# A change to a kernel

A Trainium2 kernel in raw Bass. Each change is traced through the code before it is run; then its result is given, and at the end why.

## The inputs

The reference program's inputs, by name, type and shape:

~~~text
x: float32 [16, 128, 256]
ctx_1024: float32 [16, 128, 128]
fside_BxSx2_0: float32 [16, 128, 2]
L0_xattn_Wq: float32 [256, 256]
L0_xattn_Wkv: float32 [128, 512]
L0_xattn_Wout: float32 [256, 256]
L0_xattn_bout: float32 [256]
L0_ffn_gate_w: float32 [32, 256]
L0_ffn_w_gate_up: float32 [32, 256, 352]
L0_ffn_w_down: float32 [32, 176, 256]
L0_ffn_ws_gate_up: float32 [256, 704]
L0_ffn_ws_down: float32 [352, 256]
~~~

## The kernel

This version passes the check below. Parts that the changes do not touch are left out, as marked.

~~~python
from contextlib import ExitStack
import numpy as np
import concourse.bass as bass
from concourse import mybir
ALU = mybir.AluOpType
ACT = mybir.ActivationFunctionType
AX = mybir.AxisListType
F32 = mybir.dt.float32
F16 = mybir.dt.float16
U32 = mybir.dt.uint32
P = 128
NB, D, DC = 16, 256, 128
NH, HD = 32, 8
QUADS, SLOT = NH // 4, 32
DK = D // P
MAXROW = 3 * HD
SCALE = float(1.0 / np.sqrt(np.float32(HD)))
EPS = 1e-5
TWO_PI = 6.283185
BIG = 12582912.0
NE, INNER, TOPK, CAP = 32, 176, 6, 48
GROUPS, TOPG = 8, 3
SHARED = 2 * INNER
ROUTE_SCALE = 16.0
RESIDENT, LOT = 20, 2
IH = INNER // 2
T = NB * P
NPAIR, LANE = NE // 2, 64
COUNT_ACT = 4
class Batch:
    def __init__(self, half, par):
        self.half, self.par = half + par // 2, par % 2
        self.n = 2 * self.half + self.par
    def __add__(self, k):
        return Batch(self.half, self.par + k) if k >= 0 or self.par + k >= 0 else Batch(self.half - 1, self.par + k + 2)
def at_least(eng, sem, count):
    if not isinstance(count, int) or count > 0:
        eng.wait_ge(sem, count)
def build(nc, x, ctx_in, pos, wq, wkv, wout, bout, gate_w, w_gu, w_dn, ws_gu, ws_dn, out):
    with ExitStack() as es:
        def keep(name, shape, dt=F32):
            return es.enter_context(nc.sbuf_tensor(name, shape, dt))
        def sem(name):
            return es.enter_context(nc.semaphore(name))
        X = keep("X", [P, NB, D])
        identf = keep("identf", [P, P])
        st2 = keep("st2", [P, NB, 6])
        ring = Ring(nc, keep, sem, w_gu, w_dn)
        attention(nc, sem, X, identf, st2, ring, x, ctx_in, pos, wq, wkv, wout, bout)
        mixture(nc, sem, X, identf, st2, ring, gate_w, ws_gu, ws_dn, out)
class Ring:
    def __init__(self, nc, keep, sem, w_gu, w_dn):
        self.gu = keep("ring_gu", [P, RESIDENT, DK, 2 * INNER])
        self.dn = keep("ring_dn", [IH, RESIDENT, 2, D])
        self.lot_in = [sem(f"lot_in{n}") for n in range(RESIDENT // LOT)]
        self.w_gu = w_gu.rearrange("e (c p) f -> p e c f", p=P)
        self.w_dn = w_dn.rearrange("e (p m) n -> p e m n", m=2)
    def load(self, eng, lot):
        e, place = lot * LOT, lot % len(self.lot_in)
        a = place * LOT
        for k in range(LOT):
            eng.dma_start(self.gu[:, a + k, :, :], self.w_gu[:, e + k]).then_inc(self.lot_in[place], 16)
        eng.dma_start(self.dn[:, a:a + LOT, :, :], self.w_dn[:, e:e + LOT]).then_inc(self.lot_in[place], 16)
    LOADS = 16 * (LOT + 1)
def attention(nc, sem, X, identf, st2, ring, x, ctx_in, pos, wq, wkv, wout, bout):
    with ExitStack() as es:
        def sb(name, shape, dt=F32):
            return es.enter_context(nc.sbuf_tensor(name, shape, dt))
        POS = sb("POS", [P, NB, 2])
        WQ = sb("WQ", [P, DK, D])
        WKV = sb("WKV", [P, 2 * D])
        WO = sb("WO", [P, DK, D])
        BO = sb("BO", [P, D])
        identh = sb("identh", [P, P], F16)
        CT = [sb(f"CT{i}", [P, DC]) for i in range(2)]
# ... lines 76 to 84 left out
        V = [sb(f"V{i}", [P, NH, SLOT]) for i in range(2)]
# ... lines 86 to 88 left out
        OT = [sb(f"OT{i}", [P, 4, P]) for i in range(2)]
# ... lines 90 to 98 left out
        RC = sb("RC", [P, NB, 4, 2])
        RS = sb("RS", [P, NB, 4, 2])
        bank = [es.enter_context(nc.psum_tensor(f"bank{i}", [P, 512], F32)) for i in range(8)]
# ... lines 102 to 128 left out
        def inside(b, lo=0, hi=NB - 1):
            return not isinstance(b.n, int) or lo <= b.n <= hi
        block = es.enter_context(nc.Block())
        @block.sync
        def _(sp):
            sp.dma_start(POS[:, :, :], pos.rearrange("b p a -> p b a")).then_inc(pos_in, 16)
            for c in range(4):
                sp.dma_start(X[:, 4 * c:4 * c + 4, :], xr[:, 4 * c:4 * c + 4, :]).then_inc(x_in[c], 16)
                if c == 0:
                    sp.dma_start(CT[0][:, :], ctx_in[0]).then_inc(ctx_in_s[0], 16)
                    sp.dma_start(WQ[:, :, :], wq.rearrange("(c p) n -> p c n", p=P)).then_inc(w_in, 16)
                    sp.dma_start(WKV[:, :], wkv).then_inc(w_in, 16)
                    sp.dma_start(WO[:, :, :], wout.rearrange("(c p) n -> p c n", p=P)).then_inc(w_in, 16)
                    sp.dma_start(BO[:, :], bout.rearrange("(a n) -> a n", a=1).broadcast_to([P, D])).then_inc(bo_in, 16)
            sp.wait_ge(consts, 8)
            def period(b):
                m1, m4 = b + 1, b + 4
                if inside(m1):
                    at_least(sp, v_ok, m1.n + 1)
                    for j in range(4):
                        sp.dma_start(kz[m1.par][32 * j:32 * j + 32, j, :, :],
                                     kT[32 * j:32 * j + 32, :, :]).then_inc(kz_in[m1.par], 16)
                for g in (1, 3, 5, 7):
                    who, half = (b, (g + 3) // 2) if g < 5 else (m1, (g - 5) // 2)
                    if inside(who):
                        k = 4 * who.n + half
                        sp.wait_ge(mxs_ok, k + 1)
                        sp.dma_start(qst[who.par][MAXROW:P:SLOT, 2 * half:2 * half + 2, :],
                                     mxs[half % 2][:, :]).then_inc(mr_in[half % 2], 16)
                    if g == 1 and inside(m4):
                        at_least(sp, xcT_mm, m4.n - 1)
                        sp.wait_ge(consts, 8)
                        sp.dma_start(CT[m4.par][:, :], ctx_in[m4.n]).then_inc(ctx_in_s[m4.par], 16)
            periods(sp, period)
        @block.gpsimd
        def _(pool):
# ... lines 165 to 167 left out
                pool.memset(kz[i][:, :, :, :], 0.0).then_inc(consts, 1)
                pool.memset(V[i][:, :, HD + 1:SLOT], 0.0).then_inc(consts, 1)
                pool.memset(V[i][:, :, HD:HD + 1], 1.0).then_inc(consts, 1)
            pool.wait_ge(consts, 2)
            for m in (identf, identh):
                pool.affine_select(out=m[:, :], in_=m[:, :], compare_op=ALU.not_equal, fill=1.0, base=0,
                                   pattern=[[-1, P]], channel_multiplier=1).then_inc(consts2, 1)
# ... lines 175 to 206 left out
        def _(act):
            for lot in range(RESIDENT // LOT):
                ring.load(act, lot)
            act.wait_ge(turn_s, 5)
            act.activation(ang[:, :, :, :, :], turns[:, :, :, :, :], ACT.Sin, scale=TWO_PI).then_inc(sin_s, 1)
            act.wait_ge(mv1_ok, 2)
            act.activation(rs1[:, :, 0], nb1[:, :, 0], ACT.Sqrt).then_inc(std1, 1)
# ... lines 214 to 389 left out
            def transpose_max(m, half):
                pe.wait_ge(max_ok, QUADS * m.n + 2 * half + 2)
                pe.transpose(SB[1][0:8, 0:P // 2].bitcast(F16), mx[half % 2][:, :, :], identh[:, :]).then_inc(mxT_mm, 1)
# ... lines 393 to 461 left out
                        if inside(who):
                            transpose_max(who, half)
            periods(pe, period)
def mixture(nc, sem, X, identf, st2, ring, gate_w, ws_gu, ws_dn, out):
    G4, R = 4, CAP // 4
    FC = [(0, 128), (128, 128), (256, SHARED - 256)]
    ROW = D + NE
    with ExitStack() as es:
        def sb(name, shape, dt=F32):
            return es.enter_context(nc.sbuf_tensor(name, shape, dt))
        table = nc.dram_tensor("table", (T, ROW), F32, kind="Internal").ap()
        odd = nc.dram_tensor("odd", (T + CAP, D), F32, kind="Internal").ap()
        hT = sb("hT", [P, DK, T])
        h = [sb(f"h{i}", [P, D]) for i in range(2)]
        mv2 = sb("mv2", [P, NB, 2])
        rs2 = sb("rs2", [P, NB])
        nb2 = sb("nb2", [P, NB])
        gw = sb("gw", [NE, D])
        gwT = sb("gwT", [P, DK, NE])
        WSG = sb("WSG", [P, DK, 2 * SHARED])
        WSD = sb("WSD", [P, 3, D])
        zero = sb("zero", [P, D])
        gv = sb("gv", [P, NB, 8])
        gi = sb("gi", [P, NB, 8], U32)
        io8 = sb("io8", [P, GROUPS])
        ex = sb("ex", [P, NB, NE])
        wt = sb("wt", [P, NB, NE])
# ... lines 489 to 495 left out
        cum = sb("cum", [P, T], F16)
        thr = sb("thr", [P, R])
        thr_half = sb("thr_half", [P, R])
        tok = sb("tok", [P, R])
        toki = sb("toki", [P, R], U32)
        own = sb("own", [P, NE])
        io64 = sb("io64", [P, 2 * LANE])
        place = sb("place", [P, R, 2 * LANE])
        tw = sb("tw", [P, R, 2, NE])
        xg = sb("xg", [P, R, ROW])
        xgf = xg[:, :, :].rearrange("p r d -> p (r d)")
        junk, junk2 = (xgf[:, i * T // 2:(i + 1) * T // 2].bitcast(F16) for i in range(2))
        chosen4 = xgf[:, T:T + NB * G4 * NE // 2].bitcast(F16).rearrange("p (b g e) -> p b g e", b=NB, g=G4)
        xbT = sb("xbT", [P, DK, NE * CAP + LANE - CAP])
        sc = xbT[:, 0, 0:NB * NE].rearrange("p (b e) -> p b e", b=NB)
        eq = [xbT[:, 0, (2 + i) * NB * NE // 2:(3 + i) * NB * NE // 2].bitcast(F16).rearrange("p (b e) -> p b e", b=NB) for i in range(2)]
        gm, gif, *kp = (xbT[:, 1, i * NB * 8:(i + 1) * NB * 8].rearrange("p (b g) -> p b g", b=NB) for i in range(2 + TOPG))
        pcol = sb("pcol", [CAP, 1])
        twp = sb("twp", [P, 2, NE])
        wpair = sb("wpair", [P, NPAIR])
        inv = sb("inv", [CAP, NE])
        dst = sb("dst", [CAP, NE], U32)
        sg = [sb(f"sg{i}", [P, 512]) for i in range(2)]
        ac = [sb(f"ac{i}", [P, 3, 512]) for i in range(2)]
        ro = [sb(f"ro{i}", [P, D]) for i in range(2)]
        acf = [ac[i][:, :, :].rearrange("p f t -> p (f t)") for i in range(2)]
        es_ = [acf[i][:, 0:INNER].rearrange("p (m q) -> p m q", m=2) for i in range(2)]
        ea = [acf[i][:, INNER:2 * INNER].rearrange("p (m q) -> p m q", m=2) for i in range(2)]
        eaT = [acf[i][0:IH, 2 * INNER:2 * INNER + 2 * P].rearrange("p (m q) -> p m q", m=2) for i in range(2)]
        ys = [acf[i // 2][:, 640 + D * (i % 2):640 + D * (i % 2) + D] for i in range(3)]
        bank = [es.enter_context(nc.psum_tensor(f"mbank{i}", [P, 512], F32)) for i in range(8)]
        GU, DN, TB, LG = bank[0:4], bank[4], bank[5:7], bank[7]
        EB, YB, ET = bank[0:3], bank[3:5], bank[5:7]
        w2_in, gw_in, zero_ok, zero_in = sem("w2_in"), sem("gw_in"), sem("zero_ok"), sem("zero_in")
        mc_ok, mc2_ok = sem("mc_ok"), sem("mc2_ok")
        mv2_ok, std2, rs2_ok = sem("mv2_ok"), sem("std2"), sem("rs2_ok")
        h_ok, h_in, hT_mm, hT_ok = sem("h_ok"), [sem(f"h_in{i}") for i in range(2)], sem("hT_mm"), sem("hT_ok")
        gwT_mm, gwT_ok, lg_mm = sem("gwT_mm"), sem("gwT_ok"), sem("lg_mm")
        route, sc_ok, ex_ok, wt_ok, wt_in = sem("route"), sem("sc_ok"), sem("ex_ok"), sem("wt_ok"), sem("wt_in")
        chosen_ok, cum_mm, cum_ok = sem("chosen_ok"), sem("cum_mm"), sem("cum_ok")
        cnt_act, cnt_ok, toki_ok, xg_in = sem("cnt_act"), sem("cnt_ok"), sem("toki_ok"), [sem(f"xg_in{r}") for r in range(R)]
        tw_ok, tw_mm, tw48_ok, dst_ok = sem("tw_ok"), sem("tw_mm"), sem("tw48_ok"), sem("dst_ok")
        xb_mm, xb_ok = sem("xb_mm"), sem("xb_ok")
        up_mm, sg_ok, ac_ok, dn_mm, ro_ok = sem("up_mm"), sem("sg_ok"), sem("ac_ok"), sem("dn_mm"), sem("ro_ok")
        ro_in = [sem(f"ro_in{i}") for i in range(2)]
        eup_mm, es_ok, ea_ok, eaT_mm, eaT_ok, y_mm, ys_ok = (sem(n) for n in ("eup_mm", "es_ok", "ea_ok", "eaT_mm", "eaT_ok", "y_mm", "ys_ok"))
        sum_in = sem("sum_in")
        add_in = [sem("add_in_even"), sem("add_in_odd")]
        block = es.enter_context(nc.Block())
        @block.sync
        def _(sp):
            sp.dma_start(gw[:, :], gate_w).then_inc(gw_in, 16)
            sp.dma_start(WSG[:, :, :], ws_gu.rearrange("(c p) f -> p c f", p=P)).then_inc(w2_in, 16)
            sp.dma_start(WSD[:, 0:2, :], ws_dn[0:256].rearrange("(c p) n -> p c n", p=P)).then_inc(w2_in, 16)
            sp.dma_start(WSD[0:FC[2][1], 2, :], ws_dn[256:SHARED]).then_inc(w2_in, 16)
            sp.wait_ge(zero_ok, 1)
            sp.dma_start(out[T:T + CAP, :], zero[0:CAP, :]).then_inc(zero_in, 16)
            sp.dma_start(odd[0:T, :].rearrange("(b p) d -> p b d", p=P), zero[:, :].unsqueeze(1).broadcast_to([P, NB, D])).then_inc(zero_in, 16)
            sp.dma_start(odd[T:T + CAP, :], zero[0:CAP, :]).then_inc(zero_in, 16)
            for m in range(NB):
                sp.wait_ge(h_ok, m + 1)
                sp.dma_start(table[m * P:m * P + P, 0:D], h[m % 2][:, :]).then_inc(h_in[m % 2], 16)
            for m in range(NB):
                if m == 4:
                    sp.wait_ge(wt_ok, 1)
                    sp.dma_start(table[:, D:ROW].rearrange("(b p) e -> p b e", p=P), wt[:, :, :]).then_inc(wt_in, 16)
                sp.wait_ge(ro_ok, m + 1)
                sp.dma_start(out[m * P:m * P + P, :], ro[m % 2][:, :]).then_inc(ro_in[m % 2], 16)
            for lot in range(RESIDENT // LOT, NE // LOT):
                sp.wait_ge(y_mm, LOT // 2 * (lot + 1 - RESIDENT // LOT))
                ring.load(sp, lot)
        @block.gpsimd
        def _(pool):
            pool.memset(zero[:, :], 0.0).then_inc(zero_ok, 1)
            pool.memset(tri[:, :], 1.0).then_inc(mc_ok, 1)
            pool.memset(ones4[:, :], 1.0).then_inc(mc2_ok, 1)
            pool.wait_ge(mc_ok, 1)
            pool.affine_select(out=tri[:, 0:P], in_=tri[:, 0:P], compare_op=ALU.is_ge, fill=0.0, base=0,
                               pattern=[[1, P]], channel_multiplier=-1).then_inc(mc2_ok, 1)
            pool.iota(io8[:, :], [[1, GROUPS]], base=0, channel_multiplier=0, allow_small_or_imprecise_dtypes=True).then_inc(mc2_ok, 1)
            pool.iota(io32[:, :], [[1, NE]], base=0, channel_multiplier=0, allow_small_or_imprecise_dtypes=True).then_inc(mc2_ok, 1)
            pool.iota(io64[:, :], [[0, 2], [1, LANE]], base=0, channel_multiplier=0, allow_small_or_imprecise_dtypes=True).then_inc(mc2_ok, 1)
            pool.memset(xbT[:, :, NE * CAP:], 0.0).then_inc(mc2_ok, 1)
            pool.iota(pcol[:, :], [[0, 1]], base=0, channel_multiplier=1, allow_small_or_imprecise_dtypes=True).then_inc(mc2_ok, 1)
            for g in range(G4):
                rows = slice(NE * g, NE * g + NE)
                pool.wait_ge(mc2_ok, 7 + 2 * g)
                pool.iota(thr[rows, :], [[1, R]], base=R * g, channel_multiplier=0, allow_small_or_imprecise_dtypes=True).then_inc(mc2_ok, 1)
                pool.iota(own[rows, :], [[1, NE]], base=0, channel_multiplier=-1, allow_small_or_imprecise_dtypes=True).then_inc(mc2_ok, 1)
            for r in range(R):
                if r == 0:
                    pool.wait_ge(toki_ok, 1)
                    for i in range(2):
                        pool.wait_ge(h_in[i], 16 * (NB // 2))
                    pool.wait_ge(wt_in, 16)
                pool.indirect_dma_start(xg[:, r, :], None, table[:, :], bass.IndirectOffsetOnAxis(ap=toki[:, r:r + 1], axis=0)
                                        ).then_inc(xg_in[r], 16)
            pool.wait_ge(zero_in, 48)
            for i in range(2):
                pool.wait_ge(ro_in[i], 16 * (NB // 2))
            for k in range(NPAIR):
                for w, to in ((0, out), (1, odd)):
                    rows = slice(LANE * w, LANE * w + CAP)
                    pool.wait_ge(ys_ok, k + 1)
                    at_least(pool, add_in[w], 16 * k)
                    pool.indirect_dma_start(to[:, :], bass.IndirectOffsetOnAxis(ap=dst[:, 2 * k + w:2 * k + w + 1], axis=0),
                                            ys[k % 3][rows, :], None, compute_op=ALU.add).then_inc(add_in[w], 16)
            for w in range(2):
                pool.wait_ge(add_in[w], 16 * NPAIR)
            pool.dma_start(out[0:T, :], odd[0:T, :], accum_op=ALU.add, max_dma_last_dim=8192).then_inc(sum_in, 16)
            pool.wait_ge(sum_in, 16)
        @block.scalar
        def _(act):
            act.wait_ge(mv2_ok, 2)
            act.activation(rs2[:, :], nb2[:, :], ACT.Sqrt).then_inc(std2, 1)
            act.wait_ge(gwT_mm, 1)
            act.copy(gwT[:, :, :], TB[0][:, 0:DK * NE].rearrange("p (c e) -> p c e", c=DK)).then_inc(gwT_ok, 1)
            act.wait_ge(rs2_ok, 2)
            for m in range(NB):
                at_least(act, hT_mm, m - 1)
                at_least(act, h_in[m % 2], 16 * (m // 2))
                act.activation(h[m % 2][:, :], X[:, m, :], ACT.Identity, bias=nb2[:, m:m + 1],
                               scale=rs2[:, m:m + 1]).then_inc(h_ok, 1)
            def gate(k, f):
                c, n = 3 * k + f, FC[f][1]
                act.wait_ge(up_mm, c + 1)
                at_least(act, ac_ok, c - 1)
                act.activation(sg[c % 2][0:n, :], GU[2 * (c % 2)][0:n, :], ACT.Silu).then_inc(sg_ok, 1)
            for f in range(3):
                gate(0, f)
            act.wait_ge(sc_ok, 1)
            act.activation(ex[:, :, :], sc[:, :, :], ACT.Exp).then_inc(ex_ok, 1)
            for k in range(1, 4):
                for f in range(3):
                    gate(k, f)
                if k == 2:
                    act.wait_ge(cum_ok, 4)
                    act.wait_ge(cnt_ok, 1)
                    for r in range(R - COUNT_ACT, R):
                        if r > R - COUNT_ACT:
                            act.wait_ge(cnt_act, r - (R - COUNT_ACT))
                        act.activation(junk2, cum[:, :], ACT.Sign, bias=thr_half[:, r:r + 1], scale=-1.0,
                                       accum_out=tok[:, r:r + 1]).then_inc(cnt_act, 1)
            for r in range(R):
                act.wait_ge(xb_mm, r + 1)
                for c in range(DK):
                    ins = act.copy(xbT[:, c, 0:NE * CAP].rearrange("p (e g r) -> p r g e", e=NE, g=G4)[:, r],
                                   TB[r % 2][:, c * P:c * P + P].rearrange("p (g e) -> p g e", g=G4))
                ins.then_inc(xb_ok, 1)
            def evac_eaT(k):
                act.wait_ge(eaT_mm, k + 1)
                at_least(act, y_mm, k - 1)
                act.copy(eaT[k % 2][:, :, :], ET[k % 2][0:IH, 0:2 * P].rearrange("p (m q) -> p m q", m=2)).then_inc(eaT_ok, 1)
            for k in range(NPAIR):
                act.wait_ge(eup_mm, k + 1)
                at_least(act, ea_ok, k - 1)
                act.activation(es_[k % 2][:, :, :], EB[k % 3][:, 0:INNER].rearrange("p (q m) -> p m q", m=2), ACT.Silu).then_inc(es_ok, 1)
                if k:
                    evac_eaT(k - 1)
            evac_eaT(NPAIR - 1)
        @block.vector
        def _(dve):
            done = [0]
            def step(ins):
                done[0] += 1
                ins.then_inc(route, 1)
                dve.wait_ge(route, done[0])
# ... lines 663 to 670 left out
            dve.scalar_tensor_tensor(out=nb2[:, :], in0=mv2[:, :, 0], scalar=-1.0, in1=rs2[:, :],
                                     op0=ALU.mult, op1=ALU.mult).then_inc(rs2_ok, 1)
            for m in range(NB):
                dve.wait_ge(hT_mm, m + 1)
                dve.tensor_copy(hT[:, :, m * P:m * P + P], TB[m % 2][:, 0:D].rearrange("p (c t) -> p c t", c=DK)).then_inc(hT_ok, 1)
            def gated(k, f):
                c, n = 3 * k + f, FC[f][1]
                dve.wait_ge(sg_ok, c + 1)
                at_least(dve, dn_mm, 4 * (k - 1))
                dve.tensor_tensor(ac[k % 2][0:n, f, :], GU[2 * (c % 2) + 1][0:n, :], sg[c % 2][0:n, :], ALU.mult).then_inc(ac_ok, 1)
            def residual(m):
                dve.wait_ge(dn_mm, m + 1)
                at_least(dve, ro_in[m % 2], 16 * (m // 2))
                dve.tensor_tensor(ro[m % 2][:, :], DN[:, 0:D], X[:, m, :], ALU.add).then_inc(ro_ok, 1)
            dve.wait_ge(lg_mm, NB)
            dve.wait_ge(mc2_ok, 7 + 2 * G4)
            lg = LG[:, :].rearrange("p (b g k) -> p b g k", b=NB, g=GROUPS)
            step(dve.tensor_reduce(gm[:, :, :], lg, axis=AX.X, op=ALU.max))
# ... lines 689 to 691 left out
            for m in range(NB):
                ins = dve.max_index(gi[:, m, :], gv[:, m, :], gm[:, m, :])
            step(ins)
            gated(0, 0)
            step(dve.tensor_copy(gif[:, :, :], gi[:, :, :]))
            for k in range(TOPG):
                ins = dve.tensor_tensor(kp[k][:, :, :], io8[:, :].unsqueeze(1).broadcast_to([P, NB, GROUPS]),
# ... lines 699 to 703 left out
                                   kp[0][:, :, :].unsqueeze(3).broadcast_to([P, NB, GROUPS, NE // GROUPS]), ALU.mult))
            step(dve.tensor_reduce(smx[:, :], sc[:, :, :], axis=AX.X, op=ALU.max))
            dve.tensor_tensor(sc[:, :, :], sc[:, :, :], smx[:, :].unsqueeze(2).broadcast_to([P, NB, NE]), ALU.subtract).then_inc(sc_ok, 1)
            gated(0, 1)
            gated(0, 2)
            dve.wait_ge(ex_ok, 1)
            step(dve.tensor_reduce(ssum[:, :], ex[:, :, :], axis=AX.X, op=ALU.add))
            step(dve.reciprocal(smx[:, :], ssum[:, :]))
            dve.scalar_tensor_tensor(out=wt[:, :, :], in0=ex[:, :, :], scalar=ROUTE_SCALE,
                                     in1=smx[:, :].unsqueeze(2).broadcast_to([P, NB, NE]), op0=ALU.mult, op1=ALU.mult).then_inc(wt_ok, 1)
            for m in range(4):
                residual(m)
            for m in range(NB):
                ins = dve.max(gv[:, m, :], ex[:, m, :])
            step(ins)
            for m in range(NB):
                ins = dve.max_index(gi[:, m, :], gv[:, m, :], ex[:, m, :])
            step(ins)
            gated(1, 0)
            step(dve.tensor_copy(eih[:, :, :], gi[:, :, :]))
            for k in range(TOPK):
                to = chosen if k == 0 else eq[k % 2]
# ... lines 726 to 729 left out
            for g in range(G4):
                ins = dve.tensor_copy(chosen4[:, :, g, :], chosen[:, :, :])
            ins.then_inc(chosen_ok, 1)
            gated(1, 1)
            gated(1, 2)
            step(dve.tensor_scalar(own[:, :], own[:, :], 0.0, None, ALU.is_equal))
            step(dve.tensor_tensor(place[:, :, :], io64[:, :].unsqueeze(1).broadcast_to([P, R, 2 * LANE]),
                                   thr[:, :].unsqueeze(2).broadcast_to([P, R, 2 * LANE]), ALU.is_equal))
            dve.tensor_scalar(thr_half[:, :], thr[:, :], 0.5, None, ALU.add).then_inc(cnt_ok, 1)
            for c in range(4):
                dve.wait_ge(cum_mm, c + 1)
                dve.tensor_copy(cum[:, 512 * c:512 * c + 512], TB[c % 2][:, :]).then_inc(cum_ok, 1)
            for m in range(4, 8):
                residual(m)
            dve.wait_ge(cum_ok, 4)
            def count(r):
                step(dve.tensor_scalar(junk, cum[:, :], thr[:, r:r + 1], None, ALU.is_le, ALU.add,
                                       accum_out=tok[:, r:r + 1]))
            n = R - COUNT_ACT
            for f in range(3):
                for r in range(f * n // 3, (f + 1) * n // 3):
                    count(r)
                gated(2, f)
            dve.wait_ge(cnt_act, COUNT_ACT)
            step(dve.tensor_scalar(tok[:, n:R], tok[:, n:R], 0.5, T / 2, ALU.mult, ALU.add))
            dve.tensor_scalar(toki[:, :], tok[:, :], float(T - 1), None, ALU.min).then_inc(toki_ok, 1)
            own_r = own[:, :].unsqueeze(1).broadcast_to([P, R, NE])
            dve.tensor_tensor(tw[:, :, 0, :], own_r, tok[:, :].unsqueeze(2).broadcast_to([P, R, NE]), ALU.mult)
            for m in range(8, 12):
                residual(m)
            for f in range(3):
                gated(3, f)
            for m in range(12, 16):
                residual(m)
            for r in range(R):
                dve.wait_ge(xg_in[r], 16)
            dve.tensor_tensor(tw[:, :, 1, :], own_r, xg[:, :, D:ROW], ALU.mult).then_inc(tw_ok, 1)
            dve.wait_ge(tw_mm, 1)
            step(dve.tensor_copy(twp[:, :, :], LG[:, 0:2 * NE].rearrange("p (a e) -> p a e", a=2)))
# ... lines 769 to 788 left out
        def _(pe):
# ... lines 790 to 799 left out
            for m in range(NB):
                pe.wait_ge(h_ok, m + 1)
                at_least(pe, hT_ok, m - 1)
                for c in range(DK):
                    ins = pe.transpose(TB[m % 2][:, c * P:c * P + P], h[m % 2][:, c * P:c * P + P], identf[:, :])
                ins.then_inc(hT_mm, 1)
                if m:
                    logits(m - 1)
            logits(NB - 1)
            pe.wait_ge(w2_in, 48)
            def up(k, f):
                i, (a, n) = 3 * k + f, FC[f]
                at_least(pe, ac_ok, i - 1)
                for w in range(2):
                    for c in range(DK):
                        ins = pe.matmul(GU[2 * (i % 2) + w][0:n, :], WSG[:, c, w * SHARED + a:w * SHARED + a + n],
                                        hT[:, c, 512 * k:512 * k + 512], start=(c == 0), stop=(c == DK - 1))
                ins.then_inc(up_mm, 1)
            def down(m):
                k, j = m // 4, m % 4
                pe.wait_ge(ac_ok, 3 * k + 3)
                at_least(pe, ro_ok, m)
                for f in range(3):
                    n = FC[f][1]
                    ins = pe.matmul(DN[:, 0:D], ac[k % 2][0:n, f, j * P:j * P + P], WSD[0:n, f, :], start=(f == 0), stop=(f == 2))
                ins.then_inc(dn_mm, 1)
            def cumulate(c):
                at_least(pe, cum_ok, c - 1)
                for i in range(4 * c + 4):
                    a = max(i - 4 * c, 0) * P
                    rhs = tri[:, 0:512 - a] if i >= 4 * c else ones4[:, :]
                    ins = pe.matmul(TB[c % 2][:, a:512], chosen4[:, i, :, :], rhs, start=(i == 0), stop=(i == 4 * c + 3))
                ins.then_inc(cum_mm, 1)
# ... lines 833 to 835 left out
            for m in range(4):
                down(m)
            up(1, 1)
            pe.wait_ge(chosen_ok, 1)
            for c in range(2):
                cumulate(c)
            up(1, 2)
            for c in range(2, 4):
                cumulate(c)
            up(2, 0)
            for m in range(4, 8):
                down(m)
            up(2, 1)
            up(2, 2)
            up(3, 0)
# ... lines 851 to 860 left out
                    ins = pe.transpose(TB[r % 2][:, c * P:c * P + P], xg[:, r, c * P:c * P + P], identf[:, :])
                ins.then_inc(xb_mm, 1)
            pe.wait_ge(tw_ok, 1)
            for r in range(R):
                ins = pe.matmul(LG[:, 0:2 * NE], place[:, r, :], tw[:, r, :, :], start=(r == 0), stop=(r == R - 1))
            ins.then_inc(tw_mm, 1)
            pe.wait_ge(xb_ok, R)
# ... lines 868 to 901 left out
_INS = ["x", "ctx_1024", "fside_BxSx2_0", "L0_xattn_Wq", "L0_xattn_Wkv", "L0_xattn_Wout", "L0_xattn_bout",
        "L0_ffn_gate_w", "L0_ffn_w_gate_up", "L0_ffn_w_down", "L0_ffn_ws_gate_up", "L0_ffn_ws_down"]
def kernel(**inputs):
# ... lines 905 to 908 left out
    for name in _INS:
        a = np.ascontiguousarray(inputs[name])
        arrays[f"in_{name}"] = a
        args.append(nc.dram_tensor(f"in_{name}", a.shape, F32, kind="ExternalInput").ap())
    out = nc.dram_tensor("out", (T + CAP, D), F32, kind="ExternalOutput").ap()
# ... lines 914 to 917 left out
~~~

## The check

Each version is built for the chip and then run in the instruction-level simulator with its race detector on. The run must end, and the outputs must be finite and agree with the reference within bounds. A version can fail by a data race, a semaphore race, a deadlock, NaN or inf, wrong values, a read of memory that it has not written, or a refusal by the build. The simulator fills memory that was never written with NaN and refuses most reads of bytes that still belong to an earlier tile. The race detector takes semaphore waits and drains, with what follows from them, as order. Queue order serves between TensorE's matmuls and transposes, except in the row-tile case below; on another engine it does not order a compute instruction's write after an earlier compute instruction's read, whatever the distance. It also counts as data races, when nothing orders them, two engines on one PSUM bank and 32-partition quadrant, reads included; two matmuls from different row tiles of one tiling mode into one bank and quadrant; and two Pool instructions in which different Q7 cores both read or both write the same 16 partitions, the cores being counted from each operand's start partition. A wait on an engine's compute instruction covers its earlier compute instructions. Most reads of SBUF or PSUM bytes last written under another tensor's name are refused, padding included.

## Change 1, to the kernel above

~~~diff
--- before.py
+++ after.py
@@ -46,8 +46,9 @@
         identf = keep("identf", [P, P])
         st2 = keep("st2", [P, NB, 6])
         ring = Ring(nc, keep, sem, w_gu, w_dn)
-        attention(nc, sem, X, identf, st2, ring, x, ctx_in, pos, wq, wkv, wout, bout)
-        mixture(nc, sem, X, identf, st2, ring, gate_w, ws_gu, ws_dn, out)
+        ahead = Ahead(nc, keep, sem, gate_w, ws_gu, ws_dn, out)
+        attention(nc, sem, X, identf, st2, ring, ahead, x, ctx_in, pos, wq, wkv, wout, bout)
+        mixture(nc, sem, X, identf, st2, ring, ahead, out)
 class Ring:
     def __init__(self, nc, keep, sem, w_gu, w_dn):
         self.gu = keep("ring_gu", [P, RESIDENT, DK, 2 * INNER])
@@ -62,7 +63,27 @@
             eng.dma_start(self.gu[:, a + k, :, :], self.w_gu[:, e + k]).then_inc(self.lot_in[place], 16)
         eng.dma_start(self.dn[:, a:a + LOT, :, :], self.w_dn[:, e:e + LOT]).then_inc(self.lot_in[place], 16)
     LOADS = 16 * (LOT + 1)
-def attention(nc, sem, X, identf, st2, ring, x, ctx_in, pos, wq, wkv, wout, bout):
+class Ahead:
+    def __init__(self, nc, keep, sem, gate_w, ws_gu, ws_dn, out):
+        self.gw = keep("gw", [NE, D])
+        self.WSG = keep("WSG", [P, DK, 2 * SHARED])
+        self.WSD = keep("WSD", [P, 3, D])
+        self.zero = keep("zero", [P, D])
+        self.odd = nc.dram_tensor("odd", (T + CAP, D), F32, kind="Internal").ap()
+        self.gw_in, self.w2_in, self.zero_ok, self.zero_in = sem("gw_in"), sem("w2_in"), sem("zero_ok"), sem("zero_in")
+        self.sources = gate_w, ws_gu, ws_dn, out
+    def load(self, eng):
+        gate_w, ws_gu, ws_dn, out = self.sources
+        eng.dma_start(self.gw[:, :], gate_w).then_inc(self.gw_in, 16)
+        eng.dma_start(self.WSG[:, :, :], ws_gu.rearrange("(c p) f -> p c f", p=P)).then_inc(self.w2_in, 16)
+        eng.dma_start(self.WSD[:, 0:2, :], ws_dn[0:2 * P].rearrange("(c p) n -> p c n", p=P)).then_inc(self.w2_in, 16)
+        eng.dma_start(self.WSD[0:SHARED - 2 * P, 2, :], ws_dn[2 * P:SHARED]).then_inc(self.w2_in, 16)
+        eng.wait_ge(self.zero_ok, 1)
+        eng.dma_start(out[T:T + CAP, :], self.zero[0:CAP, :]).then_inc(self.zero_in, 16)
+        eng.dma_start(self.odd[0:T, :].rearrange("(b p) d -> p b d", p=P),
+                      self.zero[:, :].unsqueeze(1).broadcast_to([P, NB, D])).then_inc(self.zero_in, 16)
+        eng.dma_start(self.odd[T:T + CAP, :], self.zero[0:CAP, :]).then_inc(self.zero_in, 16)
+def attention(nc, sem, X, identf, st2, ring, ahead, x, ctx_in, pos, wq, wkv, wout, bout):
     with ExitStack() as es:
         def sb(name, shape, dt=F32):
             return es.enter_context(nc.sbuf_tensor(name, shape, dt))
@@ -168,6 +189,7 @@
                 pool.memset(kz[i][:, :, :, :], 0.0).then_inc(consts, 1)
                 pool.memset(V[i][:, :, HD + 1:SLOT], 0.0).then_inc(consts, 1)
                 pool.memset(V[i][:, :, HD:HD + 1], 1.0).then_inc(consts, 1)
+            pool.memset(ahead.zero[:, :], 0.0).then_inc(ahead.zero_ok, 1)
             pool.wait_ge(consts, 2)
             for m in (identf, identh):
                 pool.affine_select(out=m[:, :], in_=m[:, :], compare_op=ALU.not_equal, fill=1.0, base=0,
@@ -207,6 +229,7 @@
         def _(act):
             for lot in range(RESIDENT // LOT):
                 ring.load(act, lot)
+            ahead.load(act)
             act.wait_ge(turn_s, 5)
             act.activation(ang[:, :, :, :, :], turns[:, :, :, :, :], ACT.Sin, scale=TWO_PI).then_inc(sin_s, 1)
             act.wait_ge(mv1_ok, 2)
@@ -462,25 +485,24 @@
                         if inside(who):
                             transpose_max(who, half)
             periods(pe, period)
-def mixture(nc, sem, X, identf, st2, ring, gate_w, ws_gu, ws_dn, out):
+def mixture(nc, sem, X, identf, st2, ring, ahead, out):
     G4, R = 4, CAP // 4
     FC = [(0, 128), (128, 128), (256, SHARED - 256)]
+    COUNTED = [r for n in range(R - COUNT_ACT) for r in (n, n + R - COUNT_ACT) if n < COUNT_ACT or r == n]
+    HB = 6
+    H_STORED = [16 * len(range(i, NB // 2, HB // 2)) for i in range(HB // 2)]
     ROW = D + NE
     with ExitStack() as es:
         def sb(name, shape, dt=F32):
             return es.enter_context(nc.sbuf_tensor(name, shape, dt))
         table = nc.dram_tensor("table", (T, ROW), F32, kind="Internal").ap()
-        odd = nc.dram_tensor("odd", (T + CAP, D), F32, kind="Internal").ap()
+        gw, WSG, WSD, odd = ahead.gw, ahead.WSG, ahead.WSD, ahead.odd
+        gw_in, w2_in, zero_in = ahead.gw_in, ahead.w2_in, ahead.zero_in
         hT = sb("hT", [P, DK, T])
-        h = [sb(f"h{i}", [P, D]) for i in range(2)]
         mv2 = sb("mv2", [P, NB, 2])
         rs2 = sb("rs2", [P, NB])
         nb2 = sb("nb2", [P, NB])
-        gw = sb("gw", [NE, D])
         gwT = sb("gwT", [P, DK, NE])
-        WSG = sb("WSG", [P, DK, 2 * SHARED])
-        WSD = sb("WSD", [P, 3, D])
-        zero = sb("zero", [P, D])
         gv = sb("gv", [P, NB, 8])
         gi = sb("gi", [P, NB, 8], U32)
         io8 = sb("io8", [P, GROUPS])
@@ -503,13 +525,12 @@
         place = sb("place", [P, R, 2 * LANE])
         tw = sb("tw", [P, R, 2, NE])
         xg = sb("xg", [P, R, ROW])
-        xgf = xg[:, :, :].rearrange("p r d -> p (r d)")
-        junk, junk2 = (xgf[:, i * T // 2:(i + 1) * T // 2].bitcast(F16) for i in range(2))
-        chosen4 = xgf[:, T:T + NB * G4 * NE // 2].bitcast(F16).rearrange("p (b g e) -> p b g e", b=NB, g=G4)
+        chosen4 = xg[:, :, :].rearrange("p r d -> p (r d)")[:, 0:NB * G4 * NE // 2].bitcast(F16).rearrange("p (b g e) -> p b g e", b=NB, g=G4)
         xbT = sb("xbT", [P, DK, NE * CAP + LANE - CAP])
         sc = xbT[:, 0, 0:NB * NE].rearrange("p (b e) -> p b e", b=NB)
         eq = [xbT[:, 0, (2 + i) * NB * NE // 2:(3 + i) * NB * NE // 2].bitcast(F16).rearrange("p (b e) -> p b e", b=NB) for i in range(2)]
         gm, gif, *kp = (xbT[:, 1, i * NB * 8:(i + 1) * NB * 8].rearrange("p (b g) -> p b g", b=NB) for i in range(2 + TOPG))
+        junk, junk2 = (xbT[:, i, 0:T // 2].bitcast(F16) for i in range(2))
         pcol = sb("pcol", [CAP, 1])
         twp = sb("twp", [P, 2, NE])
         wpair = sb("wpair", [P, NPAIR])
@@ -518,18 +539,19 @@
         sg = [sb(f"sg{i}", [P, 512]) for i in range(2)]
         ac = [sb(f"ac{i}", [P, 3, 512]) for i in range(2)]
         ro = [sb(f"ro{i}", [P, D]) for i in range(2)]
+        h = ac[1][:, :, :].rearrange("p f t -> p (f t)").rearrange("p (b d) -> p b d", d=D)
         acf = [ac[i][:, :, :].rearrange("p f t -> p (f t)") for i in range(2)]
         es_ = [acf[i][:, 0:INNER].rearrange("p (m q) -> p m q", m=2) for i in range(2)]
         ea = [acf[i][:, INNER:2 * INNER].rearrange("p (m q) -> p m q", m=2) for i in range(2)]
         eaT = [acf[i][0:IH, 2 * INNER:2 * INNER + 2 * P].rearrange("p (m q) -> p m q", m=2) for i in range(2)]
         ys = [acf[i // 2][:, 640 + D * (i % 2):640 + D * (i % 2) + D] for i in range(3)]
         bank = [es.enter_context(nc.psum_tensor(f"mbank{i}", [P, 512], F32)) for i in range(8)]
-        GU, DN, TB, LG = bank[0:4], bank[4], bank[5:7], bank[7]
+        GU, TB, LG = bank[0:4], bank[5:7], bank[7]
+        DN = bank[4], bank[7]
         EB, YB, ET = bank[0:3], bank[3:5], bank[5:7]
-        w2_in, gw_in, zero_ok, zero_in = sem("w2_in"), sem("gw_in"), sem("zero_ok"), sem("zero_in")
         mc_ok, mc2_ok = sem("mc_ok"), sem("mc2_ok")
         mv2_ok, std2, rs2_ok = sem("mv2_ok"), sem("std2"), sem("rs2_ok")
-        h_ok, h_in, hT_mm, hT_ok = sem("h_ok"), [sem(f"h_in{i}") for i in range(2)], sem("hT_mm"), sem("hT_ok")
+        h_ok, h_in, hT_mm, hT_ok = sem("h_ok"), [sem(f"h_in{i}") for i in range(HB // 2)], sem("hT_mm"), sem("hT_ok")
         gwT_mm, gwT_ok, lg_mm = sem("gwT_mm"), sem("gwT_ok"), sem("lg_mm")
         route, sc_ok, ex_ok, wt_ok, wt_in = sem("route"), sem("sc_ok"), sem("ex_ok"), sem("wt_ok"), sem("wt_in")
         chosen_ok, cum_mm, cum_ok = sem("chosen_ok"), sem("cum_mm"), sem("cum_ok")
@@ -537,36 +559,28 @@
         tw_ok, tw_mm, tw48_ok, dst_ok = sem("tw_ok"), sem("tw_mm"), sem("tw48_ok"), sem("dst_ok")
         xb_mm, xb_ok = sem("xb_mm"), sem("xb_ok")
         up_mm, sg_ok, ac_ok, dn_mm, ro_ok = sem("up_mm"), sem("sg_ok"), sem("ac_ok"), sem("dn_mm"), sem("ro_ok")
-        ro_in = [sem(f"ro_in{i}") for i in range(2)]
+        dn_ok, ro_in = sem("dn_ok"), sem("ro_in")
         eup_mm, es_ok, ea_ok, eaT_mm, eaT_ok, y_mm, ys_ok = (sem(n) for n in ("eup_mm", "es_ok", "ea_ok", "eaT_mm", "eaT_ok", "y_mm", "ys_ok"))
         sum_in = sem("sum_in")
         add_in = [sem("add_in_even"), sem("add_in_odd")]
         block = es.enter_context(nc.Block())
         @block.sync
         def _(sp):
-            sp.dma_start(gw[:, :], gate_w).then_inc(gw_in, 16)
-            sp.dma_start(WSG[:, :, :], ws_gu.rearrange("(c p) f -> p c f", p=P)).then_inc(w2_in, 16)
-            sp.dma_start(WSD[:, 0:2, :], ws_dn[0:256].rearrange("(c p) n -> p c n", p=P)).then_inc(w2_in, 16)
-            sp.dma_start(WSD[0:FC[2][1], 2, :], ws_dn[256:SHARED]).then_inc(w2_in, 16)
-            sp.wait_ge(zero_ok, 1)
-            sp.dma_start(out[T:T + CAP, :], zero[0:CAP, :]).then_inc(zero_in, 16)
-            sp.dma_start(odd[0:T, :].rearrange("(b p) d -> p b d", p=P), zero[:, :].unsqueeze(1).broadcast_to([P, NB, D])).then_inc(zero_in, 16)
-            sp.dma_start(odd[T:T + CAP, :], zero[0:CAP, :]).then_inc(zero_in, 16)
-            for m in range(NB):
-                sp.wait_ge(h_ok, m + 1)
-                sp.dma_start(table[m * P:m * P + P, 0:D], h[m % 2][:, :]).then_inc(h_in[m % 2], 16)
-            for m in range(NB):
-                if m == 4:
-                    sp.wait_ge(wt_ok, 1)
-                    sp.dma_start(table[:, D:ROW].rearrange("(b p) e -> p b e", p=P), wt[:, :, :]).then_inc(wt_in, 16)
-                sp.wait_ge(ro_ok, m + 1)
-                sp.dma_start(out[m * P:m * P + P, :], ro[m % 2][:, :]).then_inc(ro_in[m % 2], 16)
+            for j in range(NB // 2):
+                sp.wait_ge(h_ok, 2 * j + 2)
+                i = j % (HB // 2)
+                sp.dma_start(table[2 * j * P:2 * j * P + 2 * P, 0:D].rearrange("(b p) d -> p b d", p=P),
+                             h[:, 2 * i:2 * i + 2, :]).then_inc(h_in[i], 16)
+            sp.wait_ge(wt_ok, 1)
+            sp.dma_start(table[:, D:ROW].rearrange("(b p) e -> p b e", p=P), wt[:, :, :]).then_inc(wt_in, 16)
+            for k in range(4):
+                sp.wait_ge(ro_ok, 4 * k + 4)
+                sp.dma_start(out[512 * k:512 * k + 512, :].rearrange("(b p) d -> p b d", p=P), X[:, 4 * k:4 * k + 4, :]).then_inc(ro_in, 16)
             for lot in range(RESIDENT // LOT, NE // LOT):
                 sp.wait_ge(y_mm, LOT // 2 * (lot + 1 - RESIDENT // LOT))
                 ring.load(sp, lot)
         @block.gpsimd
         def _(pool):
-            pool.memset(zero[:, :], 0.0).then_inc(zero_ok, 1)
             pool.memset(tri[:, :], 1.0).then_inc(mc_ok, 1)
             pool.memset(ones4[:, :], 1.0).then_inc(mc2_ok, 1)
             pool.wait_ge(mc_ok, 1)
@@ -582,17 +596,45 @@
                 pool.wait_ge(mc2_ok, 7 + 2 * g)
                 pool.iota(thr[rows, :], [[1, R]], base=R * g, channel_multiplier=0, allow_small_or_imprecise_dtypes=True).then_inc(mc2_ok, 1)
                 pool.iota(own[rows, :], [[1, NE]], base=0, channel_multiplier=-1, allow_small_or_imprecise_dtypes=True).then_inc(mc2_ok, 1)
-            for r in range(R):
-                if r == 0:
-                    pool.wait_ge(toki_ok, 1)
-                    for i in range(2):
-                        pool.wait_ge(h_in[i], 16 * (NB // 2))
-                    pool.wait_ge(wt_in, 16)
-                pool.indirect_dma_start(xg[:, r, :], None, table[:, :], bass.IndirectOffsetOnAxis(ap=toki[:, r:r + 1], axis=0)
-                                        ).then_inc(xg_in[r], 16)
+            def gated(k, f):
+                n = FC[f][1]
+                pool.wait_ge(sg_ok, 3 * k + f + 1)
+                pool.tensor_tensor(ac[k % 2][0:n, f, :], ac[k % 2][0:n, f, :], sg[(3 * k + f) % 2][0:n, :], ALU.mult).then_inc(ac_ok, 1)
+            def residual(k):
+                for m in range(4 * k, 4 * k + 4):
+                    pool.wait_ge(dn_ok, m + 1)
+                    pool.tensor_tensor(X[:, m, :], X[:, m, :], ro[m % 2][:, :], ALU.add).then_inc(ro_ok, 1)
+            def gather(i):
+                for n in range(3 * i, 3 * i + 3):
+                    pool.wait_ge(toki_ok, n + 1)
+                    r = COUNTED[n]
+                    pool.indirect_dma_start(xg[:, r, :], None, table[:, :], bass.IndirectOffsetOnAxis(ap=toki[:, r:r + 1], axis=0)
+                                            ).then_inc(xg_in[r], 16)
+            pool.wait_ge(mc2_ok, 7 + 2 * G4)
+            for f in range(3):
+                gated(0, f)
+            gated(1, 0)
+            residual(0)
+            gated(1, 1)
+            gated(1, 2)
+            gated(2, 0)
+            residual(1)
+            gated(2, 1)
+            for i in range(HB // 2):
+                pool.wait_ge(h_in[i], H_STORED[i])
+            pool.wait_ge(wt_in, 16)
+            gather(0)
+            gated(2, 2)
+            gather(1)
+            gated(3, 0)
+            gather(2)
+            residual(2)
+            gather(3)
+            gated(3, 1)
+            gated(3, 2)
+            residual(3)
             pool.wait_ge(zero_in, 48)
-            for i in range(2):
-                pool.wait_ge(ro_in[i], 16 * (NB // 2))
+            pool.wait_ge(ro_in, 16 * 4)
             for k in range(NPAIR):
                 for w, to in ((0, out), (1, odd)):
                     rows = slice(LANE * w, LANE * w + CAP)
@@ -612,30 +654,57 @@
             act.copy(gwT[:, :, :], TB[0][:, 0:DK * NE].rearrange("p (c e) -> p c e", c=DK)).then_inc(gwT_ok, 1)
             act.wait_ge(rs2_ok, 2)
             for m in range(NB):
-                at_least(act, hT_mm, m - 1)
-                at_least(act, h_in[m % 2], 16 * (m // 2))
-                act.activation(h[m % 2][:, :], X[:, m, :], ACT.Identity, bias=nb2[:, m:m + 1],
+                at_least(act, hT_mm, m - HB + 1)
+                at_least(act, h_in[m % HB // 2], 16 * (m // HB))
+                act.activation(h[:, m % HB, :], X[:, m, :], ACT.Identity, bias=nb2[:, m:m + 1],
                                scale=rs2[:, m:m + 1]).then_inc(h_ok, 1)
             def gate(k, f):
                 c, n = 3 * k + f, FC[f][1]
                 act.wait_ge(up_mm, c + 1)
                 at_least(act, ac_ok, c - 1)
-                act.activation(sg[c % 2][0:n, :], GU[2 * (c % 2)][0:n, :], ACT.Silu).then_inc(sg_ok, 1)
-            for f in range(3):
-                gate(0, f)
+                act.activation(sg[c % 2][0:n, :], GU[2 * (c % 2)][0:n, :], ACT.Silu)
+                if c == 3:
+                    for i in range(HB // 2):
+                        act.wait_ge(h_in[i], H_STORED[i])
+                at_least(act, dn_mm, 4 * (k - 1))
+                act.copy(ac[k % 2][0:n, f, :], GU[2 * (c % 2) + 1][0:n, :]).then_inc(sg_ok, 1)
+            def shared_rows(k):
+                for m in range(4 * k, 4 * k + 4):
+                    act.wait_ge(dn_mm, m + 1)
+                    at_least(act, ro_ok, m - 1)
+                    act.copy(ro[m % 2][:, :], DN[m % 2][:, 0:D]).then_inc(dn_ok, 1)
+            def count(n):
+                r = R - COUNT_ACT + n
+                if n == 0:
+                    act.wait_ge(cum_ok, 4)
+                    act.wait_ge(cnt_ok, 1)
+                else:
+                    act.wait_ge(cnt_act, n)
+                act.activation(junk2, cum[:, :], ACT.Sign, bias=thr_half[:, r:r + 1], scale=-1.0,
+                               accum_out=tok[:, r:r + 1]).then_inc(cnt_act, 1)
+            gate(0, 0)
+            gate(0, 1)
             act.wait_ge(sc_ok, 1)
             act.activation(ex[:, :, :], sc[:, :, :], ACT.Exp).then_inc(ex_ok, 1)
-            for k in range(1, 4):
-                for f in range(3):
-                    gate(k, f)
-                if k == 2:
-                    act.wait_ge(cum_ok, 4)
-                    act.wait_ge(cnt_ok, 1)
-                    for r in range(R - COUNT_ACT, R):
-                        if r > R - COUNT_ACT:
-                            act.wait_ge(cnt_act, r - (R - COUNT_ACT))
-                        act.activation(junk2, cum[:, :], ACT.Sign, bias=thr_half[:, r:r + 1], scale=-1.0,
-                                       accum_out=tok[:, r:r + 1]).then_inc(cnt_act, 1)
+            gate(0, 2)
+            gate(1, 0)
+            shared_rows(0)
+            gate(1, 1)
+            gate(1, 2)
+            gate(2, 0)
+            shared_rows(1)
+            count(0)
+            gate(2, 1)
+            count(1)
+            gate(2, 2)
+            count(2)
+            gate(3, 0)
+            count(3)
+            shared_rows(2)
+            gate(3, 1)
+            gate(3, 2)
+            shared_rows(3)
+            act.wait_ge(toki_ok, R)
             for r in range(R):
                 act.wait_ge(xb_mm, r + 1)
                 for c in range(DK):
@@ -673,15 +742,6 @@
             for m in range(NB):
                 dve.wait_ge(hT_mm, m + 1)
                 dve.tensor_copy(hT[:, :, m * P:m * P + P], TB[m % 2][:, 0:D].rearrange("p (c t) -> p c t", c=DK)).then_inc(hT_ok, 1)
-            def gated(k, f):
-                c, n = 3 * k + f, FC[f][1]
-                dve.wait_ge(sg_ok, c + 1)
-                at_least(dve, dn_mm, 4 * (k - 1))
-                dve.tensor_tensor(ac[k % 2][0:n, f, :], GU[2 * (c % 2) + 1][0:n, :], sg[c % 2][0:n, :], ALU.mult).then_inc(ac_ok, 1)
-            def residual(m):
-                dve.wait_ge(dn_mm, m + 1)
-                at_least(dve, ro_in[m % 2], 16 * (m // 2))
-                dve.tensor_tensor(ro[m % 2][:, :], DN[:, 0:D], X[:, m, :], ALU.add).then_inc(ro_ok, 1)
             dve.wait_ge(lg_mm, NB)
             dve.wait_ge(mc2_ok, 7 + 2 * G4)
             lg = LG[:, :].rearrange("p (b g k) -> p b g k", b=NB, g=GROUPS)
@@ -692,7 +752,6 @@
             for m in range(NB):
                 ins = dve.max_index(gi[:, m, :], gv[:, m, :], gm[:, m, :])
             step(ins)
-            gated(0, 0)
             step(dve.tensor_copy(gif[:, :, :], gi[:, :, :]))
             for k in range(TOPG):
                 ins = dve.tensor_tensor(kp[k][:, :, :], io8[:, :].unsqueeze(1).broadcast_to([P, NB, GROUPS]),
@@ -704,22 +763,17 @@
                                    kp[0][:, :, :].unsqueeze(3).broadcast_to([P, NB, GROUPS, NE // GROUPS]), ALU.mult))
             step(dve.tensor_reduce(smx[:, :], sc[:, :, :], axis=AX.X, op=ALU.max))
             dve.tensor_tensor(sc[:, :, :], sc[:, :, :], smx[:, :].unsqueeze(2).broadcast_to([P, NB, NE]), ALU.subtract).then_inc(sc_ok, 1)
-            gated(0, 1)
-            gated(0, 2)
             dve.wait_ge(ex_ok, 1)
             step(dve.tensor_reduce(ssum[:, :], ex[:, :, :], axis=AX.X, op=ALU.add))
             step(dve.reciprocal(smx[:, :], ssum[:, :]))
             dve.scalar_tensor_tensor(out=wt[:, :, :], in0=ex[:, :, :], scalar=ROUTE_SCALE,
                                      in1=smx[:, :].unsqueeze(2).broadcast_to([P, NB, NE]), op0=ALU.mult, op1=ALU.mult).then_inc(wt_ok, 1)
-            for m in range(4):
-                residual(m)
             for m in range(NB):
                 ins = dve.max(gv[:, m, :], ex[:, m, :])
             step(ins)
             for m in range(NB):
                 ins = dve.max_index(gi[:, m, :], gv[:, m, :], ex[:, m, :])
             step(ins)
-            gated(1, 0)
             step(dve.tensor_copy(eih[:, :, :], gi[:, :, :]))
             for k in range(TOPK):
                 to = chosen if k == 0 else eq[k % 2]
@@ -730,8 +784,6 @@
             for g in range(G4):
                 ins = dve.tensor_copy(chosen4[:, :, g, :], chosen[:, :, :])
             ins.then_inc(chosen_ok, 1)
-            gated(1, 1)
-            gated(1, 2)
             step(dve.tensor_scalar(own[:, :], own[:, :], 0.0, None, ALU.is_equal))
             step(dve.tensor_tensor(place[:, :, :], io64[:, :].unsqueeze(1).broadcast_to([P, R, 2 * LANE]),
                                    thr[:, :].unsqueeze(2).broadcast_to([P, R, 2 * LANE]), ALU.is_equal))
@@ -739,28 +791,17 @@
             for c in range(4):
                 dve.wait_ge(cum_mm, c + 1)
                 dve.tensor_copy(cum[:, 512 * c:512 * c + 512], TB[c % 2][:, :]).then_inc(cum_ok, 1)
-            for m in range(4, 8):
-                residual(m)
             dve.wait_ge(cum_ok, 4)
-            def count(r):
-                step(dve.tensor_scalar(junk, cum[:, :], thr[:, r:r + 1], None, ALU.is_le, ALU.add,
-                                       accum_out=tok[:, r:r + 1]))
-            n = R - COUNT_ACT
-            for f in range(3):
-                for r in range(f * n // 3, (f + 1) * n // 3):
-                    count(r)
-                gated(2, f)
-            dve.wait_ge(cnt_act, COUNT_ACT)
-            step(dve.tensor_scalar(tok[:, n:R], tok[:, n:R], 0.5, T / 2, ALU.mult, ALU.add))
-            dve.tensor_scalar(toki[:, :], tok[:, :], float(T - 1), None, ALU.min).then_inc(toki_ok, 1)
+            for n, r in enumerate(COUNTED):
+                if r < R - COUNT_ACT:
+                    step(dve.tensor_scalar(junk, cum[:, :], thr[:, r:r + 1], None, ALU.is_le, ALU.add,
+                                           accum_out=tok[:, r:r + 1]))
+                else:
+                    dve.wait_ge(cnt_act, r - (R - COUNT_ACT) + 1)
+                    step(dve.tensor_scalar(tok[:, r:r + 1], tok[:, r:r + 1], 0.5, T / 2, ALU.mult, ALU.add))
+                dve.tensor_scalar(toki[:, r:r + 1], tok[:, r:r + 1], float(T - 1), None, ALU.min).then_inc(toki_ok, 1)
             own_r = own[:, :].unsqueeze(1).broadcast_to([P, R, NE])
             dve.tensor_tensor(tw[:, :, 0, :], own_r, tok[:, :].unsqueeze(2).broadcast_to([P, R, NE]), ALU.mult)
-            for m in range(8, 12):
-                residual(m)
-            for f in range(3):
-                gated(3, f)
-            for m in range(12, 16):
-                residual(m)
             for r in range(R):
                 dve.wait_ge(xg_in[r], 16)
             dve.tensor_tensor(tw[:, :, 1, :], own_r, xg[:, :, D:ROW], ALU.mult).then_inc(tw_ok, 1)
@@ -801,7 +842,7 @@
                 pe.wait_ge(h_ok, m + 1)
                 at_least(pe, hT_ok, m - 1)
                 for c in range(DK):
-                    ins = pe.transpose(TB[m % 2][:, c * P:c * P + P], h[m % 2][:, c * P:c * P + P], identf[:, :])
+                    ins = pe.transpose(TB[m % 2][:, c * P:c * P + P], h[:, m % HB, c * P:c * P + P], identf[:, :])
                 ins.then_inc(hT_mm, 1)
                 if m:
                     logits(m - 1)
@@ -809,7 +850,7 @@
             pe.wait_ge(w2_in, 48)
             def up(k, f):
                 i, (a, n) = 3 * k + f, FC[f]
-                at_least(pe, ac_ok, i - 1)
+                at_least(pe, sg_ok, i - 1)
                 for w in range(2):
                     for c in range(DK):
                         ins = pe.matmul(GU[2 * (i % 2) + w][0:n, :], WSG[:, c, w * SHARED + a:w * SHARED + a + n],
@@ -818,10 +859,12 @@
             def down(m):
                 k, j = m // 4, m % 4
                 pe.wait_ge(ac_ok, 3 * k + 3)
-                at_least(pe, ro_ok, m)
+                at_least(pe, dn_ok, m - 1)
+                if m == 1:
+                    pe.wait_ge(sc_ok, 1)
                 for f in range(3):
                     n = FC[f][1]
-                    ins = pe.matmul(DN[:, 0:D], ac[k % 2][0:n, f, j * P:j * P + P], WSD[0:n, f, :], start=(f == 0), stop=(f == 2))
+                    ins = pe.matmul(DN[m % 2][:, 0:D], ac[k % 2][0:n, f, j * P:j * P + P], WSD[0:n, f, :], start=(f == 0), stop=(f == 2))
                 ins.then_inc(dn_mm, 1)
             def cumulate(c):
                 at_least(pe, cum_ok, c - 1)
@@ -836,15 +879,15 @@
             for m in range(4):
                 down(m)
             up(1, 1)
+            up(1, 2)
+            up(2, 0)
             pe.wait_ge(chosen_ok, 1)
             for c in range(2):
                 cumulate(c)
-            up(1, 2)
+            for m in range(4, 8):
+                down(m)
             for c in range(2, 4):
                 cumulate(c)
-            up(2, 0)
-            for m in range(4, 8):
-                down(m)
             up(2, 1)
             up(2, 2)
             up(3, 0)
@@ -861,6 +904,7 @@
                     ins = pe.transpose(TB[r % 2][:, c * P:c * P + P], xg[:, r, c * P:c * P + P], identf[:, :])
                 ins.then_inc(xb_mm, 1)
             pe.wait_ge(tw_ok, 1)
+            pe.wait_ge(dn_ok, NB)
             for r in range(R):
                 ins = pe.matmul(LG[:, 0:2 * NE], place[:, r, :], tw[:, r, :, :], start=(r == 0), stop=(r == R - 1))
             ins.then_inc(tw_mm, 1)
~~~

### Trace

1. Hunks in order.
 - `build`/`Ahead`: gw, WSG, WSD, zero, `odd` and the semaphores gw_in, w2_in, zero_ok, zero_in move to the outer scope; `ahead.load` carries seven DMAs.
 - Attention Pool: memset of zero. Attention ACT: `ahead.load(act)` after the ring loads.
 - Mixture buffers: COUNTED, HB=6, H_STORED; junk and junk2 move from xg into xbT; chosen4 moves to xg offset 0; h becomes a view of ac[1]; DN becomes banks 4 and 7; dn_ok is new, ro_in is now single.
 - SP: paired h stores, output stored from X in four DMAs.
 - Pool: gated, residual and split gathers. ACT: a copy in `gate`, shared_rows, interleaved counts, `wait_ge(toki_ok, R)`.
 - DVE: gated and residual removed; toki written per column.
 - PE: h index, `up` waits sg_ok, `down` alternates banks, cumulates reordered, dn_ok wait before the tw matmuls.

2. Preload. Does ACT block for ever on `eng.wait_ge(self.zero_ok, 1)`? The Pool memset follows only memsets in the printed lines, and its wait `consts, 2` comes after. It uses its own semaphore, so the counts of consts stay. PE waits w2_in 48 (three DMAs of 16) and Pool waits zero_in 48, both full totals. gw, WSG and WSD are written under the names that are read later. The gw_in wait lies in unseen lines.

3. Space. Mixture loses h (2048 bytes per partition). Attention gains WSG 5632, WSD 3072, gw 1024 and zero 1024 bytes, 10752 in all, beside ring_gu 56320, ring_dn 40960 and X 16384. Many attention tiles are left out, so that total cannot be formed.

4. h ring. Six slots of 256 floats fill ac[1]'s 1536 exactly.
 - m=0..5: no wait. m=6: hT_mm ≥ 1 and h_in[0] ≥ 16, so transpose 0 and store j=0 are done. m=12: hT_mm ≥ 7, h_in[0] ≥ 32 (j=0, 3). m=15: slot 3, h_in[1] ≥ 32 (j=1, 4).
 - Can two stores in flight share h_in[0]? Store j=3 needs h_ok 8, and h 6 waited for store 0, so they never overlap.
 - H_STORED is 48, 48, 32, matching j = {0,3,6}, {1,4,7}, {2,5}.
 - ac[1] is first overwritten by `gate(1, 0)`, c=3, after all H_STORED waits; PE's transposes precede the up_mm that ACT awaited. No overlap with readers remains.

5. Gates. Are GU, sg and ac reused too early?
 - `up` i=2 waits sg_ok 1; that increment sits on the GU copy, after the Silu on ACT, so both GU reads are covered. i=11 waits 10.
 - sg: c=2 waits ac_ok 1, so Pool has finished with sg[0].
 - ac: k=2 waits dn_mm 4, k=3 waits 8, so the downs of chunk k-2 are complete.
 - Pool's operands ac, sg, X and ro are all SBUF with partition start 0, so each core keeps its partitions; the iotas at other starts are closed by `pool.wait_ge(mc2_ok, 7 + 2 * G4)`, whose total is 7+8=15. The Trainium skill's ban on GpSimd touching PSUM explains the ACT copy and is respected.

6. Banks. Bank 7 holds the logits that DVE reads; is `down(1)` early? It waits sc_ok 1, incremented after DVE's lg use and the sc chain. `down(m)` waits dn_ok m-1, so the ACT copy m-2 of that bank is done: m=2 waits 1, m=15 waits 14. The tw matmuls into bank 7 wait dn_ok 16, which also frees bank 4 for YB. ACT reading one DN bank while PE writes the other involves distinct banks. GU's last ACT reads reach PE through sg_ok, ac_ok and down.

7. Residual. ro[m%2] is rewritten by ACT after ro_ok m-1, so add m-2 is done. X[:, m, :] was read by ACT before the dn_ok that Pool awaits. SP stores after ro_ok 4, 8, 12, 16; Pool waits ro_in 64 = 4 × 16 before the scatters.

8. junk in xbT.
 - junk is xbT[:,0,0:1024], over sc (0:512) and eq (512:1024). ACT's read of sc ended before ex_ok; eq is read only before chosen_ok in the printed lines, and DVE's wait on cum_mm follows PE's wait on chosen_ok, which covers earlier DVE work.
 - junk2 is xbT[:,1,0:1024], over gm, gif and kp (0:640). ACT waits cum_ok 4, later than all of those.
 - xbT evacuation by ACT after `wait_ge(toki_ok, R)`: DVE's junk writes are stepped before toki, and DVE itself waited cnt_act 4, which covers junk2. The memset tail at 1536 is untouched.

9. Counting and gathers. COUNTED = 0,8,1,9,2,10,3,11,4,5,6,7, twelve entries. Column 8 waits cnt_act 1, column 11 waits 4. Each toki column follows a step on tok.
 - gather(0) takes columns 0, 8, 1 after toki_ok 1..3. It overwrites chosen4 (1024 floats, rows 0 to 3 of xg); toki_ok follows cum_mm 4, so PE's reads are finished.
 - h_in and wt_in are waited before any gather, and SP issues the wt store before its ro_ok waits.

10. Deadlock walk.
 - PE: the printed order needs up(1,0) in the three unseen lines before `for m in range(4)`; up(1,1) follows. down(0) needs ac_ok 3; Pool's gated(0,2) needs sg_ok 3; ACT reaches gate(0,2) after sc_ok, which needs only logits on PE.
 - shared_rows(0): m=2 needs ro_ok 1; Pool enters residual(0) after gated(1,0), and ACT has done gate(1,0). PE then needs sg_ok 5 for up(2,0); ACT gives it in gate(1,1).
 - down(4..7) run between the cumulates; down(6) needs dn_ok 5, and ACT is in shared_rows(1). m=6 there needs ro_ok 5; Pool has passed gated(2,0) on sg_ok 7. count(0) then needs cum_ok 4, with PE free for cumulates 2 and 3.
 - gather(1) includes 10, needing count(2), which follows gate(2,2): ac_ok 7, already given. gather(2) includes 11, needing count(3) after gate(3,0): ac_ok 8 and dn_mm 8, both given before. shared_rows(2) m=10 needs ro_ok 9, from Pool after gather(2). No cycle shows. The late up and down order on PE is left out in part.

11. Waits removed with DVE's gated and residual: sg_ok, dn_mm, ro_in. Did a same-engine overwrite lean on them? smx is rewritten by reciprocal after ex_ok, which ACT raises after sc_ok covers the subtract. gv's second write follows stepped max_index reads; gi's follows the stepped gif copy. cum reads follow `wait_ge(cum_ok, 4)`. None depended on the removed waits.

12. Weighing: no printed line yields a fault. The riskiest new access is h inside ac[1] against the first gate of chunk 1, closed by the H_STORED waits at `c == 3`; next is junk2 in xbT, closed by cum_ok 4 and toki_ok R. The residue is attention's space and the unseen PE lines. The forecast is a pass.

Verdict before the run: it passes the check (chance of passing: 82 in 100).

### Result

The version passed the check.

## Why change 1 passed

A near version failed with a data race:

~~~text
RaceCondition: Serialization hazard (Pool instruction with Q7 core 0 writing SBUF partitions 96-111 then Pool instruction with Q7 core 6 writing SBUF partitions 96-111): the earlier instruction is Pool instruction #148 and engine Pool is only synchronized with Pool instructions through #146 when the current instruction issues; two Q7 cores both reading, or both writing, the same 16 SBUF partitions at the same time can corrupt data and hang the Pool engine (seen on trn2 hardware). Make the Pool engine wait for the earlier instruction's completion before it issues the current one.
Earlier instruction:
[cut]
~~~

From that version to this one:

~~~diff
--- before.py
+++ after.py
@@ -611,4 +611,5 @@
                     pool.indirect_dma_start(xg[:, r, :], None, table[:, :], bass.IndirectOffsetOnAxis(ap=toki[:, r:r + 1], axis=0)
                                             ).then_inc(xg_in[r], 16)
+            pool.wait_ge(mc2_ok, 7 + 2 * G4)
             for f in range(3):
                 gated(0, f)
~~~

The easiest place to break was Pool's first `gated(0, 0)`, newly following Pool's iotas. By the check's rule, Q7 cores are counted from the operand's start partition. At `g == 3`, `rows` starts at 96, so core 0 writes partitions 96-111 of `thr` and `own`. `gated(0, 0)` writes `ac[0][0:128]` from partition 0, so core 6 writes that same range. The check counts such a pair as a race unless a Pool wait or an explicit drain covers the earlier instruction.

The loop's own wait is 7+2·3 = 13. It covers the iotas through `g == 2`, not the last two. `sg_ok` does not help: `gate(0, 0)` on ACT runs before `act.wait_ge(sc_ok, 1)`, so it does not follow from DVE's wait on `mc2_ok`.

`pool.wait_ge(mc2_ok, 7 + 2 * G4)` asks for 7+8 = 15, the full total, so all eight iotas are complete.

The near version differs only by that line. Its message names core 0 then core 6 on 96-111, Pool synchronized through #146, the earlier instruction #148. This fits the last `own` iota, likely, with `gated(0, 0)` the likely later one.

In the kernel before the change `gated` ran on DVE, and Pool's printed work after the iotas was DMA behind `toki_ok`. The Trainium skill's GPSIMD page likewise says consecutive Pool instructions are no barrier between cores.

The trace in hindsight. The forecast was right. Step 5 decided it: it named "the iotas at other starts" and closed them with the wait at 7+8=15, exactly the line the near version lacks. It did not work out cores 0 and 6 on partitions 96-111, nor why the loop's 13 falls short, and step 12 ranked h inside `ac[1]` as riskiest. The pass settles step 3's attention space, which could not be summed, and, for the simulator, step 10's order, which placed `up(1, 0)` in unseen lines by inference. Step 2's gw_in wait also lay in left-out lines. Behaviour on the chip is not run.

To carry over. When elementwise work moves onto Pool after Pool instructions that start at another partition, count cores from each operand's start and check that a wait reaches the last of those instructions, not just the one before it.
